# A change to a kernel

A Trainium2 kernel in raw Bass. Each change is traced through the code before it is run; then its result is given, and at the end why.

## The inputs

The reference program's inputs, by name, type and shape:

~~~text
L0_attn_x: float32 [2, 1024, 128]
L0_attn_Wq: float32 [128, 128]
L0_attn_bq: float32 [128]
L0_attn_Wk: float32 [128, 128]
L0_attn_bk: float32 [128]
L0_attn_Wv: float32 [128, 128]
L0_attn_bv: float32 [128]
L0_attn_Wp: float32 [128, 128]
L0_attn_bp: float32 [128]
L0_attn_rel_bias_table: float32 [32, 16]
L0_ffn_Wr: float32 [128, 8]
L0_ffn_norm_w: float32 [8, 128]
L0_ffn_Wg: float32 [8, 128, 256]
L0_ffn_Wu: float32 [8, 128, 256]
L0_ffn_Wd: float32 [8, 256, 128]
L0_ffn_f_norm: float32 [128]
L0_ffn_fWg: float32 [128, 64]
L0_ffn_fWu: float32 [128, 64]
L0_ffn_fWd: float32 [64, 128]
~~~

## The kernel

This version passes the check below. Parts that the changes do not touch are left out, as marked.

~~~python
from contextlib import ExitStack
import concourse.bass as bass
from concourse import mybir
F32 = mybir.dt.float32
BF16 = mybir.dt.bfloat16
U32 = mybir.dt.uint32
I32 = mybir.dt.int32
ALU = mybir.AluOpType
ACT = mybir.ActivationFunctionType
AX = mybir.AxisListType
P = 128
B, T, C = 2, 1024, 128
H, D = 16, 8
TPB = T // P
TT = B * TPB
HG = 4
NG = B * H // HG
CH = 4
NCH = TT // CH
CW = CH * P
# ... lines 21 to 27 stand in the diff
NBUF = 3
PBUF = 4
ROW = C + 4
SCALE = float(D) ** -0.5
LN_EPS, RMS_EPS = 1e-5, 1e-6
FAR = 1.0e6
BIG = 3.0e38
UNITS = [(0, 0), (0, 1), (0, 2), (0, 3), (1, 0), (1, 4), (1, 1), (1, 5), (1, 2), (1, 6), (1, 3), (1, 7)]
# ... lines 36 to 42 stand in the diff
    lo, hi = max(kt, CH * qb), min(kt + 2, CH * qb + CH)
    return (lo - CH * qb) * P, (hi - CH * qb) * P, (lo - kt) * P
NEAR = [n for n, u in enumerate(UNITS) if near(*u)[0] < near(*u)[1]]
# ... lines 46 to 81 stand in the diff
            return ctx.enter_context(nc.sbuf_tensor(name, shape, dt))
        def sem(name):
            return ctx.enter_context(nc.semaphore(name))
        q_parts = nc.dram_tensor("q_parts", [NG, 3, D, HG * T], BF16, kind="Internal")
# ... lines 86 to 88 left out
        slots = nc.dram_tensor("slots", [E_NUM * CAP, ROW], F32, kind="Internal")
        ps_slot = ctx.enter_context(nc.psum_tensor("ps_slot", [P, 2, 1024], F32))
        ps_st = ctx.enter_context(nc.psum_tensor("ps_st", [P, 3, 512], F32))
        ps_av = ctx.enter_context(nc.psum_tensor("ps_av", [P, 512], F32))
        wide = sb("wide", [P, 2 * T + 4 * P + E_NUM + TT])
        cos_t, sin_t = wide[:, 0:T], wide[:, T:2 * T]
        ident = wide[:, 2 * T:2 * T + P]
# ... lines 96 to 99 left out
        onehot = sb("onehot", [NB, 2 * NV])
        vmask = sb("vmask", [H, 2, NV])
        tab = sb("tab", [NB, H])
# ... lines 103 to 105 left out
        x_sb = sb("x_sb", [P, TT, C])
        w_attn = sb("w_attn", [P, 8, C])
        bcol = sb("bcol", [P, 2])
        bcol_perm = sb("bcol_perm", [P, 4])
        bv_row = sb("bv_row", [P, C])
        bp_row = sb("bp_row", [P, C])
# ... lines 112 to 118 stand in the diff
        v_grp = sb("v_grp", [P, NBUF, TPB, HG, VW])
        f_all = sb("f_all", [P, H * 2 * P])
        b_all = sb("b_all", [P, H * 2 * P], BF16)
        f_grp = sb("f_grp", [P, NBUF, HG, 2 * P])
        b_grp = sb("b_grp", [P, NBUF, HG, 2 * P], BF16)
        probs = sb("probs", [P, PBUF, HG, 512])
        neg_max = sb("neg_max", [P, HG, TPB])
        max_rest = sb("max_rest", [P, HG * TPB])
        max_parts = sb("max_parts", [P, 3, HG * TPB], BF16)
        max_rows = sb("max_rows", [3 * HG * TPB, P], BF16)
        y_raw = sb("y_raw", [P, 2, 512])
# ... lines 130 to 144 stand in the diff
        uT = end_a[:, TT * ROW:TT * ROW + TT * P]
        yT = [end_a[:, TT * ROW + TT * P + i * CW:TT * ROW + TT * P + (i + 1) * CW] for i in range(2)]
        x1 = end_b[:, 0:TT * C].rearrange("p (t c) -> p t c", c=C)
        fw = end_b[:, TT * C:TT * C + 2 * F4 + C]
        f_act = [end_b[:, TT * C + 2 * F4 + C + i * CW:TT * C + 2 * F4 + C + (i + 1) * CW] for i in range(2)]
        at = TT * C + 2 * F4 + C + 2 * CW
        small = end_b[:, at:at + 64 * TT]
# ... lines 152 to 171 left out
        ix8 = sb("ix8", [P, TT, 8], U32)
        sel_b = sb("sel_b", [P, TT * E_NUM], BF16)
        x_in = [sem(f"x_in{i}") for i in range(NCH)]
# ... lines 175 to 180 stand in the diff
        zeroed = sem("zeroed")
        fixed = sem("fixed")
        st_done = sem("st_done")
        mv_done = sem("mv_done")
        xn_done = sem("xn_done")
        xnT_ps = sem("xnT_ps")
        xnT_sb = sem("xnT_sb")
        qk_ps = sem("qk_ps")
        rope_half = sem("rope_half")
        rope_done = sem("rope_done")
        part_hi = sem("part_hi")
        rest_done = sem("rest_done")
        part_mid = sem("part_mid")
        part_lo = sem("part_lo")
        parts_out = [sem(f"parts_out{i}") for i in range(2)]
        v_ps = sem("v_ps")
        v_done = sem("v_done")
        bswap_ps = sem("bswap_ps")
        bswap_sb = sem("bswap_sb")
        vec_ps = sem("vec_ps")
        vec_exp = sem("vec_exp")
        vec_done = sem("vec_done")
        vec_out = sem("vec_out")
        toep_in = sem("toep_in")
        xb_done = sem("xb_done")
        stack_in = [sem(f"stack_in{i}") for i in range(NBUF)]
        slot_full = sem("slot_full")
        slot_used = sem("slot_used")
        scores = sem("scores")
        exp_done = sem("exp_done")
# ... lines 211 to 217 left out
        mrows_in = sem("mrows_in")
        masked = sem("masked")
        v_copied = sem("v_copied")
# ... lines 221 to 263 left out
        x_tiles = x.rearrange("b (t p) c -> p (b t) c", p=P)
# ... lines 265 to 270 left out
                return 24 * s
            return 26 * s - 3
        def base_parity(s):
# ... lines 274 to 300 stand in the diff
                                 bass.AP(tensor=q_parts, offset=n * (3 * HG * D * T) + a * (HG * D * T),
                                         ap=[[0, 3], [HG * T, D], [1, HG * T]])).then_inc(stack_in[buf], 16)
                sp.dma_start(k_stack[0:QK_ROWS, buf, :, :].rearrange("p g t -> p (g t)"),
                             bass.AP(tensor=k_parts, offset=n * (3 * HG * D * T),
                                     ap=[[0, 3], [HG * T, 3 * D], [1, HG * T]])).then_inc(stack_in[buf], 16)
                w = HG * 2 * P
# ... lines 307 to 317 stand in the diff
                        sp.wait_ge(near_done, NN * (s - 1))
                        sp.sem_inc(stack_free, 1)
                    load_stack((s + 1) % NG, (buf + 1) % NBUF)
# ... lines 321 to 327 stand in the diff
                    step(*a)
            sp.wait_ge(av_done, NU * NG)
            sp.wait_ge(init_out, 16 * E_NUM)
            def load_weights(e, i):
                sp.dma_start(wgu[i][:, 0:FF], Wg[bass.ds(e, 1), :, :].rearrange("a h f -> (a h) f")).then_inc(ew_in[i], 16)
                sp.dma_start(wgu[i][:, FF:2 * FF], Wu[bass.ds(e, 1), :, :].rearrange("a h f -> (a h) f")).then_inc(ew_in[i], 16)
                sp.dma_start(wdn[i], Wd[bass.ds(e, 1), :, :].rearrange("a (c p) h -> (a p) c h", p=P)).then_inc(ew_in[i], 16)
            def load_slots(e, i):
                src = slots[bass.ds(e * CAP, CAP), :].rearrange("(p j) c -> p j c", j=4)
                sp.dma_start(slot_in[i], src).then_inc(es_in[i], 16)
            load_weights(0, 0)
            load_weights(1, 1)
            sp.wait_ge(base_done, TT)
            sp.dma_start(out_tiles, x1).then_inc(base_out, 16)
            sp.wait_ge(dispatched, 2 * TT * 16)
            load_slots(0, 0)
            load_slots(1, 1)
            def expert(e, i):
                sp.wait_ge(eT_ps, e + 1)
                sp.wait_ge(ewt_done, 2 * e + 2)
                load_slots(e + 2, i)
                sp.wait_ge(eo_ps, e + 1)
                load_weights(e + 2, i)
            with sp.Fori(0, (E_NUM - 2) // 2) as k:
                for i in range(2):
# ... lines 353 to 359 stand in the diff
                src = w_attn[:, i, :].rearrange("p (n g d) -> p n d g", g=HG, d=D)
                plain = w_attn[:, 4 + i, :].rearrange("p (n d g) -> p n d g", g=HG, d=D)
                other = w_attn[:, 6 + i, :].rearrange("p (n d g) -> p n d g", g=HG, d=D)
                pool.tensor_copy(plain, src).then_inc(swapped, 1)
# ... lines 364 to 384 stand in the diff
                for r, u in enumerate(NEAR):
                    qb, kt = UNITS[u]
                    lo, hi, fo = near(qb, kt)
                    pr = probs[:, u % PBUF, :, lo:hi]
                    pool.wait_ge(exp_done, 48 * (s - 1) + HG * (u + 1))
                    if fo == 0:
                        diag = probs[:, u % PBUF, :, lo:lo + P]
                        pool.sem_inc(tile_seen, 1)
                        pool.affine_select(out=diag, in_=diag, compare_op=ALU.is_ge, fill=0.0, base=0,
                                           pattern=[[0, HG], [1, P]], channel_multiplier=-1).then_inc(masked, 1)
                        pool.wait_ge(masked, TPB * (s - 1) + kt + 1)
                    pool.tensor_tensor(pr, pr, f_grp[:, fbuf, :, fo:fo + hi - lo], ALU.mult).then_inc(near_done, 1)
# ... lines 397 to 410 left out
            def add_rows(e, i):
# ... lines 412 to 415 left out
                for j in range(4):
                    pool.indirect_dma_start(out[:, :], bass.IndirectOffsetOnAxis(ap=e_tok[:, i, j:j + 1], axis=0),
                                            e_out[i][:, j, :], None, bounds_check=B * T + CAP - 1,
                                            oob_is_err=True, compute_op=ALU.add).then_inc(added, 16)
            add_rows(0, 0)
            add_rows(1, 1)
            with pool.Fori(1, E_NUM // 2) as k:
                for i in range(2):
                    add_rows(2 * k + i, i)
# ... lines 425 to 437 stand in the diff
            act.dma_start(fn_col[:, :], f_norm.rearrange("(p a) -> p a", a=1)).then_inc(late_in, 16)
# ... lines 439 to 460 stand in the diff
                               ACT.Copy).then_inc(v_copied, 1)
            def step(s, buf, fill, prev=True, do_s=True, last=False):
                for what in plan(prev, do_s, True, last):
                    if what[0] == "M":
                        if positive(NU * (s - 2)):
# ... lines 466 to 481 stand in the diff
                        old = 2 * (s + back - 2) + qb + 1
                        if positive(old):
                            act.wait_ge(y_rcp_done, old)
                        act.activation(y_raw[:, qb, :], ps_av[:, :], ACT.Copy).then_inc(y_evac, 1)
            act.wait_ge(part_lo, 2 * NCH)
            act.wait_ge(parts_out[0], 48 * NCH)
# ... lines 488 to 494 stand in the diff
                for a in step_args(i):
                    step(*a)
            step(NG, NG % NBUF, 0, do_s=False, last=True)
            act.wait_ge(stack_in[NG % NBUF], 96 * (NG // NBUF + 1))
            act.dma_start(fw[:, 0:F4], fWg[:, :]).then_inc(fw_in, 16)
            act.dma_start(fw[:, F4:2 * F4], fWu[:, :]).then_inc(fw_in, 16)
            act.dma_start(fw[0:F4, 2 * F4:2 * F4 + C], fWd[:, :]).then_inc(fw_in, 16)
            for c in range(NCH):
# ... lines 503 to 505 left out
                act.activation(yT[c % 2], ps_slot[:, c % 2, 0:CW], ACT.Copy).then_inc(yT_sb, 1)
                act.wait_ge(uT_ps, c + 1)
                act.activation(uT[:, c * CW:(c + 1) * CW], ps_st[:, 0, :], ACT.Copy).then_inc(uT_sb, 1)
# ... lines 509 to 515 left out
            def expert(e, i):
# ... lines 517 to 520 left out
                for c in range(2):
# ... lines 522 to 524 left out
                    act.activation(tmp_g[:, c, :], ps_st[:, c, :], ACT.Gelu).then_inc(e_gelu, 1)
            act.wait_ge(f_act_done, NCH)
# ... lines 527 to 531 left out
        @block.tensor
        def _(pe):
            pe.wait_ge(t_in, 48)
# ... lines 535 to 553 stand in the diff
                        pe.wait_ge(rope_half, 4 * (c - 1) + 2 * i + 2)
                    pe.matmul(ps_slot[:, i, 0:512], w_attn[:, 4 + i, :], xnT[c % 2], start=True, stop=True)
                    pe.matmul(ps_slot[:, i, 512:1024], w_attn[:, 6 + i, :], xnT[c % 2], start=True,
                              stop=True).then_inc(qk_ps, 1)
                if c >= 1:
                    pe.wait_ge(v_done, c)
                for t in range(CH):
                    mm = pe.matmul(ps_st[:, 0, t * P:(t + 1) * P], xnT[c % 2][:, t * P:(t + 1) * P], w_attn[:, 2, :],
                                   start=True, stop=True)
                mm.then_inc(v_ps, 1)
            def s_unit(s, buf, k, slot, su):
                t, heads = SUNITS[su]
# ... lines 566 to 568 left out
                for j, g in enumerate(heads):
                    o = s_offset(t, j)
                    b0 = max(0, (t - 1) * P)
                    for lo in range(0, w, 512):
# ... lines 573 to 576 left out
                        if nlo < nhi:
                            f0 = nlo - (t - 1) * P
                            mm = pe.matmul(ps_slot[:, slot, o + nlo:o + nhi], ident_b[:, :],
                                           b_grp[:, buf, g, f0:f0 + nhi - nlo], start=False, stop=True)
                mm.then_inc(slot_full, 1)
            def step(s, buf, fill, prev=True, do_s=True, do_t=True, last=False):
                tbuf = (buf - 1) % NBUF
                k, slot = slot_base(s), base_parity(s)
# ... lines 585 to 605 stand in the diff
                        c0 = first_col(qb, kt)
                        vb = (tbuf + back) % NBUF
                        n = s - 1 + back
                        if u in NEAR:
                            pe.wait_ge(near_done, NN * n + NEAR.index(u) + 1)
                        else:
# ... lines 612 to 617 stand in the diff
                                           skip_group_check=True)
                        mm.then_inc(av_done, 1)
                    elif what[0] == "S":
                        s_unit(s, buf, k + n_slot, (slot + n_slot) % 2, what[1])
                        n_slot += 1
                    elif what[0] == "Y":
                        qb, back = what[1:]
                        pe.wait_ge(y_evac, 2 * (s - 1 + back) + qb + 1)
                        pe.wait_ge(slot_used, k + n_slot - 1)
                        for t in range(CH):
                            mm = pe.transpose(ps_slot[:, (slot + n_slot) % 2, t * P:(t + 1) * P],
                                              y_raw[:, qb, t * P:(t + 1) * P], ident)
                        mm.then_inc(slot_full, 1)
# ... lines 631 to 635 left out
                                     max_parts[:, :, :].rearrange("p a n -> p (a n)"), ident_b[:, :]).then_inc(slot_full, 1)
                        n_slot += 1
            pe.wait_ge(const_b, 3)
# ... lines 639 to 644 stand in the diff
                for a in step_args(i):
                    step(*a)
            step(NG, NG % NBUF, 0, do_s=False, last=True)
            for c in range(NCH):
# ... lines 649 to 652 left out
                for t in range(CH):
                    tile = c * CH + t
                    mm = pe.transpose(ps_slot[:, c % 2, t * P:(t + 1) * P], y_all[:, tile, :, :].rearrange("p a c -> p (a c)"), ident)
                mm.then_inc(yT_ps, 1)
# ... lines 657 to 714 left out
            def down(e, i):
# ... lines 716 to 718 left out
                for j in range(4):
                    for c in range(2):
                        mm = pe.matmul(ps_slot[:, 1, j * C:(j + 1) * C], gated[i][:, c, j * P:(j + 1) * P], wdn[i][:, c, :],
# ... lines 722 to 733 left out
                down(2 * k + 1, 1)
            gate_up(E_NUM - 1, 1)
            down(E_NUM - 2, 0)
# ... lines 737 to 743 stand in the diff
            def after(ins):
# ... lines 745 to 752 stand in the diff
                for _ in range(3):
# ... lines 754 to 780 stand in the diff
                    n = 2 * c + i
                    dve.wait_ge(qk_ps, n + 1)
                    if n >= 1:
                        dve.wait_ge(rope_done, n)
                    dve.scalar_tensor_tensor(out=rope_a, in0=ps_slot[:, i, 0:512], scalar=bcol_perm[:, i:i + 1],
                                             in1=cos_t[:, tok:tok + CW], op0=ALU.add, op1=ALU.mult).then_inc(rope_half, 1)
                    dve.scalar_tensor_tensor(out=rope_b, in0=ps_slot[:, i, 512:1024], scalar=bcol_perm[:, 2 + i:3 + i],
                                             in1=sin_t[:, tok:tok + CW], op0=ALU.add, op1=ALU.mult).then_inc(rope_half, 1)
                    dve.wait_ge(rope_half, 2 * n + 2)
# ... lines 790 to 813 stand in the diff
                for what in plan(prev, do_s, do_t, last):
                    if what[0] not in ("S", "Y", "M"):
                        continue
                    here = (slot + n_slot) % 2
                    if what[0] == "S":
                        t, heads = SUNITS[what[1]]
                        w = (t + 1) * P
                        pitch = s_offset(t, 1)
                        src = ps_slot[:, here, 0:pitch * len(heads)].rearrange("p (g w) -> p g w", w=pitch)[:, :, 0:w] \
# ... lines 823 to 846 left out
                    else:
                        qb, back = what[1:]
                        n = s - 1 + back
                        src = ps_slot[:, here, 0:512].rearrange("p (t g c) -> p t g c", t=CH, g=HG)
                        dve.wait_ge(slot_full, k + n_slot + 1)
                        dve.reciprocal(y_rcp[:, qb, :, :], src[:, :, :, D]).then_inc(y_rcp_done, 1)
                        dve.wait_ge(y_rcp_done, 2 * n + qb + 1)
                        hg = n % (H // HG)
                        dst = y_all[:, bass.ds((n // (H // HG)) * TPB + CH * qb, CH), bass.ds(hg, 1), :]
                        rc = y_rcp[:, qb, :, :].rearrange("p t (g a) -> p t g a", a=1)
                        rc = bass.AP(tensor=rc.tensor, offset=rc.offset, ap=[list(a) for a in rc.ap[:-1]] + [[0, D]])
# ... lines 858 to 864 stand in the diff
                for a in step_args(i):
                    step(*a)
            step(NG, NG % NBUF, 0, do_s=False, last=True)
            dve.wait_ge(stack_in[NG % NBUF], 96 * (NG // NBUF + 1))
# ... lines 869 to 873 left out
            dve.wait_ge(fw_in, 48)
            dve.tensor_scalar(fw[:, 0:2 * F4], fw[:, 0:2 * F4], fn_col[:, 0:1], None, ALU.mult).then_inc(fw_done, 1)
            RATIO, RINV, RMS, W1, W2, KEEP, S1, OVF, IDX1, IDX2, POS1, POS2, O1, O2, SUM, RS = range(16)
# ... lines 877 to 894 stand in the diff
                for t in range(CH):
                    tile = c * CH + t
                    dve.tensor_scalar(u_rows[:, tile, 0:C], x1[:, tile, :], mv[:, tile, 0:1],
                                      small[:, SUM * TT + tile:SUM * TT + tile + 1],
                                      ALU.subtract, ALU.mult).then_inc(u_done, 1)
# ... lines 900 to 905 left out
            dve.wait_ge(lg_ps, NCH)
            after(dve.tensor_tensor(arr8(LG), ps_st[:, 1, 0:TT * E_NUM].rearrange("p (t e) -> p t e", e=E_NUM),
                                    wide_col(arr3(RINV), E_NUM), ALU.mult))
            for t in range(TT):
                ins = dve.max(mx8[:, t, :], arr8(LG)[:, t, :])
# ... lines 911 to 1018 left out
def shape_constants():
# ... lines 1020 to 1030 left out
    wide = np.concatenate([np.cos(ang), np.sin(ang) * sign, k == m, k < m, plain, swap,
# ... lines 1032 to 1036 left out
    onehot = np.zeros((NB, 2, NV), np.float32)
    mask = np.zeros((H, 2, NV), np.float32)
    for y in range(NV):
        for v, n in ((0, y - (P - 1)), (1, 2 * P - 1 - y)):
            if n >= 0:
                onehot[bucket(n), v, y] += 1
                onehot[NB - 1, v, y] -= 1
                mask[:, v, y] = 1 - v
            else:
                mask[:, v, y] = -1e30 * v
# ... lines 1047 to 1053 stand in the diff
def kernel(**inputs):
    import numpy as _np
    import concourse.bacc as _bacc
    from concourse import mybir as _mybir
# ... lines 1058 to 1060 left out
    for name, a in [(n, inputs[n]) for n in _INS] + list(shape_constants().items()):
        a = _np.ascontiguousarray(a)
        arrays[f"in_{name}_dram"] = a
        args.append(nc.dram_tensor(f"in_{name}_dram", a.shape, _mybir.dt.from_np(a.dtype), kind="ExternalInput").ap())
    args.append(nc.dram_tensor("out_0_dram", (B * T + CAP, C), _mybir.dt.float32, kind="ExternalOutput").ap())
# ... lines 1066 to 1068 left out
~~~

## The check

Each version is built for the chip and then run in the instruction-level simulator with its race detector on. The run must end, and the outputs must be finite and agree with the reference within bounds. A version can fail by a data race, a semaphore race, a deadlock, NaN or inf, wrong values, a read of memory that it has not written, or a refusal by the build. The simulator fills memory that was never written with NaN and refuses most reads of bytes that still belong to an earlier tile.

## Change 1, to the kernel above

~~~diff
--- before.py
+++ after.py
@@ -21,7 +21,7 @@
 NB = 32
 NV = 3 * P
 QK_ROWS = 9 * D
-M_ROW = 96
+M_ROW = QK_ROWS
 ST_ROWS = M_ROW + 3
 VW = 32
 E_NUM, FF, F4, CAP = 8, 256, 64, 512
@@ -36,7 +36,7 @@
 NU = len(UNITS)
 SUNITS = [(0, (0, 1, 2, 3))] + [(t, hs) for t in (1, 2, 3) for hs in ((0, 1), (2, 3))] \
     + [(t, (g,)) for t in (4, 5, 6, 7) for g in range(HG)]
-S_AT = [3, 3, 3, 3, 3, 3, 3, 2]
+S_HEAD, S_SPAN = 2, 0.85
 def first_col(qb, kt):
     return max(0, kt - CH * qb) * P
 def near(qb, kt):
@@ -46,36 +46,52 @@
 NN = len(NEAR)
 def s_offset(t, k):
     return k * (t + 1) * P if t < 2 else k * 512
+def exp_plan(prev, last):
+    out = []
+    for u in range(NU):
+        w = 512 - first_col(*UNITS[u])
+        if u == 0 and prev:
+            out.append((("AV", NU - 2, -1), 256))
+        out += [(("ST", u, g), w) for g in range(HG)]
+        if u == 1 and prev:
+            out += [(("AV", NU - 1, -1), 256), (("EVAC", 1, -1), 0)]
+        if u >= 2:
+            out.append((("AV", u - 2, 0), 2 * (512 - first_col(*UNITS[u - 2]))))
+        if u == 5:
+            out.append((("EVAC", 0, 0), 0))
+        if u == 2 and prev:
+            out.append((("Y", 1, -1), 256))
+        if u == 7:
+            out.append((("Y", 0, 0), 256))
+    if last:
+        out += [(("AV", NU - 2, 0), 0), (("AV", NU - 1, 0), 0), (("EVAC", 1, 0), 0), (("Y", 1, 0), 0)]
+    return out
+def s_columns(su):
+    t, heads = SUNITS[su]
+    return len(heads) * (t + 1) * P
 def plan(prev, do_s, do_t, last):
-    out, su = [], 0
-    for u in range(NU):
-        if do_t:
-            out.append(("ST", u))
-        if u < 2 and prev:
-            out.append(("AV", NU - 2 + u, -1))
-        if u >= 2 and do_t:
-            out.append(("AV", u - 2, 0))
-        if u == 1 and prev:
-            out.append(("EVAC", 1, -1))
-        if u == 5 and do_t:
-            out.append(("EVAC", 0, 0))
-        if u == 2 and prev:
-            out.append(("Y", 1, -1))
-        if do_s and u < len(S_AT):
-            for _ in range(S_AT[u]):
-                out.append(("S", su))
-                su += 1
-        if u == 7 and do_t:
-            out.append(("Y", 0, 0))
-        if u == 10 and do_s:
+    work = exp_plan(prev, last) if do_t else []
+    out, su, at, done = [], 0, 0, 0
+    total = max(1, sum(w for _, w in work))
+    s_rest = sum(s_columns(k) for k in range(S_HEAD, len(SUNITS)))
+    turned = not do_s
+    for item, w in work + [(None, 0)]:
+        while do_s and su < len(SUNITS) and (item is None or su < S_HEAD or done / s_rest * S_SPAN <= at / total):
+            out.append(("S", su))
+            if su >= S_HEAD:
+                done += s_columns(su)
+            su += 1
+        if not turned and (item is None or (su == len(SUNITS) and at / total > S_SPAN + 0.08)):
             out.append(("M",))
-    if last:
-        out += [("AV", NU - 2, 0), ("AV", NU - 1, 0), ("EVAC", 1, 0), ("Y", 1, 0)]
+            turned = True
+        if item:
+            out.append(item)
+            at += w
     return out
 def positive(v):
     return not isinstance(v, int) or v > 0
 def layer_kernel(nc, x, Wq, bq, Wk, bk, Wv, bv, Wp, bp, table, Wr, norm_w, Wg, Wu, Wd, f_norm,
-                 fWg, fWu, fWd, c_wide, c_onehot, c_mask, c_rows, out):
+                 fWg, fWu, fWd, c_wide, c_onehot, c_mask, c_rows, c_ones, out):
     ctx = ExitStack()
     with ctx:
         def sb(name, shape, dt=F32):
@@ -112,7 +128,7 @@
         stats = sb("stats", [P, TT, 6])
         mv = sb("mv", [P, TT, 2])
         rstd = sb("rstd", [P, TT])
-        newton = sb("newton", [P, 2 * CH])
+        newton = sb("newton", [P, 2, TT])
         q_stack = sb("q_stack", [P, NBUF, HG, T], BF16)
         k_stack = sb("k_stack", [P, NBUF, HG, T], BF16)
         v_all = sb("v_all", [P, NG, TPB * HG * D])
@@ -130,15 +146,16 @@
         y_rcp = sb("y_rcp", [P, 2, CH, HG])
         y_all = sb("y_all", [P, TT, H // HG, HG * D])
         pro = probs[:, :, :, :].rearrange("p a b c -> p (a b c)")
-        xn = pro[:, 0:CW].rearrange("p (t c) -> p t c", t=CH)
-        xnT = [pro[:, CW * (1 + i):CW * (2 + i)] for i in range(2)]
-        rope_a, rope_b = pro[:, 3 * CW:4 * CW], pro[:, 4 * CW:5 * CW]
-        qk_f = [pro[:, (5 + i) * CW:(6 + i) * CW] for i in range(2)]
-        qk_rest = [pro[:, (7 + i) * CW:(8 + i) * CW] for i in range(2)]
-        part_f = [pro[:, (9 + 2 * i) * CW:(11 + 2 * i) * CW].bitcast(BF16).rearrange("p (a n) -> p a n", n=CW)
-                  for i in range(2)]
-        g_sb = pro[0:H, 13 * CW:13 * CW + NV]
-        r_sb = pro[0:H, 14 * CW:14 * CW + NV // 2].bitcast(BF16)
+        xn = [pro[:, i * CW:(i + 1) * CW].rearrange("p (t c) -> p t c", t=CH) for i in range(2)]
+        xnT = [pro[:, CW * (2 + i):CW * (3 + i)] for i in range(2)]
+        rope_a, rope_b = pro[:, 4 * CW:5 * CW], pro[:, 5 * CW:6 * CW]
+        qk_f = [pro[:, (6 + i) * CW:(7 + i) * CW] for i in range(2)]
+        qk_rest = [pro[:, (8 + i) * CW:(9 + i) * CW] for i in range(2)]
+        w = 3 * CW // 2
+        part_f = [[pro[:, 10 * CW + (2 * i + j) * w:10 * CW + (2 * i + j + 1) * w].bitcast(BF16)
+                   .rearrange("p (a n) -> p a n", n=CW) for j in range(2)] for i in range(2)]
+        g_sb = y_raw[0:H, 0, 0:NV]
+        r_sb = y_raw[0:H, 1, 0:NV // 2].bitcast(BF16)
         end_a = q_stack[:, :, :, :].rearrange("p a b c -> p (a b c)").bitcast(F32)
         end_b = k_stack[:, :, :, :].rearrange("p a b c -> p (a b c)").bitcast(F32)
         u_rows = end_a[:, 0:TT * ROW].rearrange("p (t c) -> p t c", c=ROW)
@@ -175,6 +192,8 @@
         w_in = sem("w_in")
         c_in = sem("c_in")
         t_in = sem("t_in")
+        rope_in = sem("rope_in")
+        ones_in = sem("ones_in")
         late_in = sem("late_in")
         const_b = sem("const_b")
         swapped = sem("swapped")
@@ -274,27 +293,31 @@
             return slot_base(s) % 2 if isinstance(s, int) else 1
         @block.sync
         def _(sp):
-            for c in range(NCH):
+            sp.dma_start(x_sb[:, 0:CH, :], x_tiles[:, 0:CH, :]).then_inc(x_in[0], 16)
+            for i, w in enumerate((Wq, Wk, Wv, Wp)):
+                sp.dma_start(w_attn[:, i, :], w[:, :]).then_inc(w_in, 16)
+            for c in range(1, NCH):
                 sp.dma_start(x_sb[:, c * CH:(c + 1) * CH, :], x_tiles[:, c * CH:(c + 1) * CH, :]).then_inc(x_in[c], 16)
-                if c == 0:
-                    for i, w in enumerate((Wq, Wk, Wv, Wp)):
-                        sp.dma_start(w_attn[:, i, :], w[:, :]).then_inc(w_in, 16)
-            for c in range(NCH):
+            sp.dma_start(k_stack[M_ROW:M_ROW + 3, :, :, :].rearrange("p a b c -> p (a b c)").bitcast(F32),
+                         c_ones[:, :]).then_inc(ones_in, 16)
+            def store_parts(c):
                 for i, dst in enumerate((q_parts, k_parts)):
                     sp.wait_ge(part_lo, 2 * c + i + 1)
                     for a in range(3):
                         n0, tok = (c // 2) * 4, (c % 2) * CW
                         ap = bass.AP(tensor=dst, offset=(n0 * 3 + a) * HG * D * T + tok,
                                      ap=[[3 * HG * D * T, 4], [T, HG * D], [1, CW]])
-                        sp.dma_start(ap, part_f[i][:, a, :]).then_inc(parts_out[i], 16)
+                        sp.dma_start(ap, part_f[i][c % 2][:, a, :]).then_inc(parts_out[i], 16)
             sp.wait_ge(vec_done, 2)
             for dst, vec in ((r_vec, r_sb), (g_vec, g_sb)):
                 src = bass.AP(tensor=vec.tensor, offset=vec.offset, ap=[list(vec.ap[0]), [0, P], [1, NV]])
                 sp.dma_start(dst[:, :, :], src).then_inc(vec_out, 16)
+            store_parts(0)
             sp.wait_ge(vec_out, 32)
             for dst, vec in ((b_all, r_vec), (f_all, g_vec)):
                 src = bass.AP(tensor=vec, offset=P - 1, ap=[[NV - 1, P], [P * NV, H], [1, 2 * P]])
                 sp.dma_start(dst[:, :].rearrange("p (h c) -> p h c", h=H), src).then_inc(toep_in, 16)
+            store_parts(1)
             def load_stack(n, buf):
                 for a in range(3):
                     sp.dma_start(q_stack[24 * a:24 * a + 24, buf, :, :].rearrange("p g t -> p (g t)"),
@@ -307,11 +330,15 @@
                 for dst, src in ((b_grp, b_all), (f_grp, f_all)):
                     sp.dma_start(dst[:, buf, :, :].rearrange("p g c -> p (g c)"),
                                  src[:, bass.ds((n % (H // HG)) * w, w)]).then_inc(stack_in[buf], 16)
-            sp.wait_ge(parts_out[0], NCH * 48)
-            sp.wait_ge(parts_out[1], NCH * 48)
-            sp.wait_ge(fixed, 2)
+            sp.wait_ge(parts_out[0], 2 * 48)
+            sp.wait_ge(parts_out[1], 2 * 48)
             sp.wait_ge(toep_in, 32)
             load_stack(0, 0)
+            load_stack(1, 1)
+            store_parts(2)
+            store_parts(3)
+            sp.wait_ge(parts_out[0], 4 * 48)
+            sp.wait_ge(parts_out[1], 4 * 48)
             def step(s, buf, fill, more=True):
                 if more:
                     if positive(48 * (s - 1)):
@@ -321,7 +348,7 @@
                 sp.wait_ge(mrows_sb, s + 1)
                 sp.dma_start(q_stack[M_ROW:M_ROW + 3, buf, :, :].rearrange("a g (t p) -> a (g t) p", p=P),
                              max_rows[:, :]).then_inc(mrows_in, 16)
-            step(0, 0, 0)
+            step(0, 0, 0, more=False)
             step(1, 1, 0)
             with sp.Fori(0, 2) as i:
                 for a in step_args(i):
@@ -353,7 +380,6 @@
                     expert(2 * k + i, i)
         @block.gpsimd
         def _(pool):
-            zero_views = [st[:, :, :, :].rearrange("p a b c -> p (a b c)").bitcast(F32) for st in (q_stack, k_stack)]
             pool.memset(ones_b[:, :], 1.0).then_inc(const_b, 1)
             pool.wait_ge(w_in, 64)
             for i in range(2):
@@ -364,21 +390,23 @@
                 for a in range(2):
                     d0, d1 = a * D // 2, (1 - a) * D // 2
                     pool.tensor_copy(other[:, :, d0:d0 + D // 2, :], src[:, :, d1:d1 + D // 2, :]).then_inc(swapped, 1)
-            for v in zero_views:
-                pool.memset(v, 0.0).then_inc(zeroed, 1)
             pool.memset(v_grp[:, :, :, :, :], 0.0).then_inc(zeroed, 1)
-            pool.wait_ge(zeroed, 3)
+            pool.wait_ge(zeroed, 1)
             pool.memset(v_grp[:, :, :, :, D:D + 1], 1.0).then_inc(fixed, 1)
-            pool.wait_ge(fixed, 1)
-            pool.memset(k_stack[M_ROW:M_ROW + 3, :, :, :], 1.0).then_inc(fixed, 1)
-            pool.wait_ge(fixed, 2)
             for c in range(NCH):
                 for i in range(2):
                     pool.wait_ge(part_hi, 2 * c + i + 1)
-                    pool.tensor_tensor(qk_rest[i], qk_f[i], part_f[i][:, 0, :], ALU.subtract).then_inc(rest_done, 1)
+                    if c >= 1:
+                        pool.wait_ge(part_lo, 2 * (c - 1) + i + 1)
+                    pool.tensor_tensor(qk_rest[i], qk_f[i], part_f[i][c % 2][:, 0, :], ALU.subtract).then_inc(rest_done, 1)
                 for i in range(2):
                     pool.wait_ge(part_mid, 2 * c + i + 1)
-                    pool.tensor_tensor(part_f[i][:, 2, :], qk_rest[i], part_f[i][:, 1, :], ALU.subtract).then_inc(part_lo, 1)
+                    pool.tensor_tensor(part_f[i][c % 2][:, 2, :], qk_rest[i], part_f[i][c % 2][:, 1, :],
+                                       ALU.subtract).then_inc(part_lo, 1)
+            pool.wait_ge(late_in, 64)
+            pool.wait_ge(xn_done, TT)
+            bp_all = bass.AP(tensor=bp_row, offset=0, ap=[[C, P], [0, TT], [1, C]])
+            pool.tensor_tensor(x_sb[:, :, :], x_sb[:, :, :], bp_all, ALU.add).then_inc(xb_done, 1)
             def step(s, buf, fill):
                 fbuf = (buf - 1) % NBUF
                 pool.wait_ge(stack_in[fbuf], 96 * (fill + 1))
@@ -425,13 +453,14 @@
             pool.wait_ge(added, 64 * E_NUM)
         @block.scalar
         def _(act):
-            act.dma_start(wide[:, :], c_wide[:, :]).then_inc(c_in, 16)
+            act.dma_start(wide[:, 2 * T:], c_wide[:, 2 * T:]).then_inc(c_in, 16)
             act.dma_start(bcol[:, 0:1], bq.rearrange("(p a) -> p a", a=1)).then_inc(c_in, 16)
             act.dma_start(bcol[:, 1:2], bk.rearrange("(p a) -> p a", a=1)).then_inc(c_in, 16)
-            act.dma_start(bv_row[:, :], bass.AP(tensor=bv.tensor, offset=0, ap=[[0, P], [1, C]])).then_inc(c_in, 16)
             act.dma_start(onehot[:, :], c_onehot[:, :]).then_inc(t_in, 16)
+            act.dma_start(tab[:, :], table[:, :]).then_inc(t_in, 16)
             act.dma_start(vmask[:, :, :], c_mask[:, :, :]).then_inc(t_in, 16)
-            act.dma_start(tab[:, :], table[:, :]).then_inc(t_in, 16)
+            act.dma_start(wide[:, 0:2 * T], c_wide[:, 0:2 * T]).then_inc(rope_in, 16)
+            act.dma_start(bv_row[:, :], bass.AP(tensor=bv.tensor, offset=0, ap=[[0, P], [1, C]])).then_inc(rope_in, 16)
             act.dma_start(bp_row[:, :], bass.AP(tensor=bp.tensor, offset=0, ap=[[0, P], [1, C]])).then_inc(late_in, 16)
             act.dma_start(e_norm[:, :], norm_w.rearrange("e h -> h e"), allow_slow_non_contiguous=True).then_inc(late_in, 16)
             act.dma_start(router[:, :], Wr[:, :]).then_inc(late_in, 16)
@@ -439,22 +468,25 @@
             for e in range(E_NUM):
                 act.dma_start(slots[e * CAP:(e + 1) * CAP, :], c_rows[:, :]).then_inc(init_out, 16)
             act.dma_start(out[B * T:B * T + CAP, :], c_rows[:, 0:C]).then_inc(trash_out, 16)
-            for c in range(NCH):
+            def copy_xnT(c):
                 act.wait_ge(xnT_ps, c + 1)
                 if c >= 2:
                     act.wait_ge(v_ps, c - 1)
                 act.activation(xnT[c % 2], ps_av[:, :], ACT.Copy).then_inc(xnT_sb, 1)
-                if c == 0:
-                    act.wait_ge(vec_ps, 2)
-                    act.activation(g_sb, ps_st[0:H, 1, 0:NV], ACT.Exp, scale=SCALE).then_inc(vec_exp, 1)
+            act.wait_ge(vec_ps, 2)
+            act.activation(g_sb, ps_st[0:H, 1, 0:NV], ACT.Exp, scale=SCALE).then_inc(vec_exp, 1)
+            copy_xnT(0)
+            for c in range(NCH):
+                if c + 1 < NCH:
+                    copy_xnT(c + 1)
                 for i in range(2):
                     act.wait_ge(rope_done, 2 * c + i + 1)
-                    if c >= 1:
-                        act.wait_ge(parts_out[i], 48 * c)
-                    act.activation(part_f[i][:, 0, :], qk_f[i], ACT.Copy).then_inc(part_hi, 1)
+                    if c >= 2:
+                        act.wait_ge(parts_out[i], 48 * (c - 1))
+                    act.activation(part_f[i][c % 2][:, 0, :], qk_f[i], ACT.Copy).then_inc(part_hi, 1)
                 for i in range(2):
                     act.wait_ge(rest_done, 2 * c + i + 1)
-                    act.activation(part_f[i][:, 1, :], qk_rest[i], ACT.Copy).then_inc(part_mid, 1)
+                    act.activation(part_f[i][c % 2][:, 1, :], qk_rest[i], ACT.Copy).then_inc(part_mid, 1)
             def copy_v(n, buf):
                 act.activation(v_grp[:, buf, :, :, 0:D],
                                v_all[:, bass.ds(n, 1), :].rearrange("p a (t g d) -> p (a t) g d", g=HG, d=D),
@@ -466,16 +498,15 @@
                             act.wait_ge(av_done, NU * (s - 2))
                         copy_v(s, buf)
                     if what[0] == "ST":
-                        u = what[1]
+                        u, g = what[1:]
                         qb, kt = UNITS[u]
                         c0 = first_col(qb, kt)
-                        if u >= PBUF or positive(NU * (s - 1)):
+                        if g == 0 and (u >= PBUF or positive(NU * (s - 1))):
                             act.wait_ge(av_done, NU * (s - 1) + u - PBUF + 1)
-                        for g in range(HG):
-                            n = HG * u + g
-                            act.wait_ge(scores, 48 * (s - 1) + n + 1)
-                            act.activation(probs[:, u % PBUF, g, c0:512], ps_st[:, n % 3, c0:512], ACT.Exp,
-                                           scale=SCALE).then_inc(exp_done, 1)
+                        n = HG * u + g
+                        act.wait_ge(scores, 48 * (s - 1) + n + 1)
+                        act.activation(probs[:, u % PBUF, g, c0:512], ps_st[:, n % 3, c0:512], ACT.Exp,
+                                       scale=SCALE).then_inc(exp_done, 1)
                     if what[0] == "EVAC":
                         qb, back = what[1:]
                         act.wait_ge(av_done, NU * (s + back) - (NU - 4 if qb == 0 else 0))
@@ -488,7 +519,7 @@
             act.wait_ge(parts_out[1], 48 * NCH)
             act.wait_ge(vec_out, 32)
             act.wait_ge(v_done, NCH)
-            act.wait_ge(fixed, 2)
+            act.wait_ge(fixed, 1)
             copy_v(0, 0)
             step(1, 1, 0, prev=False)
             with act.Fori(0, 2) as i:
@@ -535,19 +566,23 @@
             for v in range(2):
                 pe.matmul(ps_st[0:H, 1 + v, 0:NV], tab[:, :], onehot[:, v * NV:(v + 1) * NV],
                           start=True, stop=True).then_inc(vec_ps, 1)
-            pe.wait_ge(c_in, 64)
+            pe.wait_ge(c_in, 48)
             for i in range(2):
                 mm = pe.matmul(ps_st[:, 0, 2 * i:2 * i + 2], swap[:, i * P:(i + 1) * P], bcol[:, :], start=True, stop=True)
             mm.then_inc(bswap_ps, 1)
             pe.wait_ge(swapped, 6)
             pe.wait_ge(bswap_sb, 1)
-            for c in range(NCH):
+            def turn_xn(c):
                 pe.wait_ge(xn_done, CH * (c + 1))
                 if c >= 1:
                     pe.wait_ge(xnT_sb, c)
                 for t in range(CH):
-                    mm = pe.transpose(ps_av[:, t * P:(t + 1) * P], xn[:, t, :], ident)
+                    mm = pe.transpose(ps_av[:, t * P:(t + 1) * P], xn[c % 2][:, t, :], ident)
                 mm.then_inc(xnT_ps, 1)
+            turn_xn(0)
+            for c in range(NCH):
+                if c + 1 < NCH:
+                    turn_xn(c + 1)
                 pe.wait_ge(xnT_sb, c + 1)
                 for i in range(2):
                     if c >= 1:
@@ -585,21 +620,19 @@
                 n_slot = 0
                 if do_s:
                     pe.wait_ge(stack_in[buf], 96 * (fill + 1))
-                if do_t:
-                    pe.wait_ge(mrows_in, 16 * s)
-                    pe.wait_ge(v_copied, s)
                 for what in plan(prev, do_s, do_t, last):
                     if what[0] == "ST":
-                        u = what[1]
+                        u, g = what[1:]
                         qb, kt = UNITS[u]
                         c0 = first_col(qb, kt)
-                        for g in range(HG):
-                            n = HG * u + g
-                            if n >= 3 or positive(48 * (s - 1)):
-                                pe.wait_ge(exp_done, 48 * (s - 1) + n - 2)
-                            pe.matmul(ps_st[:, n % 3, c0:512], k_stack[0:ST_ROWS, tbuf, g, kt * P:(kt + 1) * P],
-                                      q_stack[0:ST_ROWS, tbuf, g, qb * 512 + c0:qb * 512 + 512],
-                                      start=True, stop=True).then_inc(scores, 1)
+                        n = HG * u + g
+                        if n == 0:
+                            pe.wait_ge(mrows_in, 16 * s)
+                        if n >= 3 or positive(48 * (s - 1)):
+                            pe.wait_ge(exp_done, 48 * (s - 1) + n - 2)
+                        pe.matmul(ps_st[:, n % 3, c0:512], k_stack[0:ST_ROWS, tbuf, g, kt * P:(kt + 1) * P],
+                                  q_stack[0:ST_ROWS, tbuf, g, qb * 512 + c0:qb * 512 + 512],
+                                  start=True, stop=True).then_inc(scores, 1)
                     elif what[0] == "AV":
                         u, back = what[1:]
                         qb, kt = UNITS[u]
@@ -612,6 +645,8 @@
                             pe.wait_ge(exp_done, 48 * n + HG * (u + 1))
                         if u in (0, 4) and positive(2 * n + (u == 4)):
                             pe.wait_ge(y_evac, 2 * n + (1 if u == 4 else 0))
+                        if u == 0:
+                            pe.wait_ge(v_copied, n + 1)
                         for g in range(HG):
                             mm = pe.matmul(ps_av[32 * g:32 * g + VW, c0:512], v_grp[:, vb, kt, g, :],
                                            probs[:, u % PBUF, g, c0:512], start=(u in (0, 4)), stop=(u in (3, 11)),
@@ -639,6 +674,7 @@
             pe.wait_ge(rope_half, 4 * NCH)
             pe.wait_ge(v_done, NCH)
             pe.wait_ge(vec_done, 2)
+            pe.wait_ge(ones_in, 16)
             step(0, 0, 0, prev=False, do_t=False)
             step(1, 1, 0, prev=False)
             with pe.Fori(0, 2) as i:
@@ -737,7 +773,7 @@
             down(E_NUM - 1, 1)
         @block.vector
         def _(dve):
-            dve.wait_ge(c_in, 64)
+            dve.wait_ge(c_in, 48)
             dve.tensor_copy(ident_b[:, :], ident).then_inc(const_b, 1)
             dve.tensor_copy(below_b[:, :], below).then_inc(const_b, 1)
             own = [0]
@@ -745,8 +781,8 @@
                 own[0] += 1
                 ins.then_inc(in_order, 1)
                 dve.wait_ge(in_order, own[0])
-            def rsqrt(dst, src, eps):
-                v, t = newton[:, 0:CH], newton[:, CH:2 * CH]
+            def rsqrt(dst, src, eps, n):
+                v, t = newton[:, 0, 0:n], newton[:, 1, 0:n]
                 after(dve.tensor_scalar(v, src, eps, None, ALU.add))
                 after(dve.tensor_scalar(dst.bitcast(U32), v.bitcast(U32), 1, None, ALU.logical_shift_right))
                 after(dve.tensor_scalar(dst.bitcast(I32), dst.bitcast(I32), -1.0, float(0x5F3759DF), ALU.mult, ALU.add))
@@ -754,27 +790,39 @@
                     after(dve.tensor_tensor(t, dst, dst, ALU.mult))
                     after(dve.scalar_tensor_tensor(out=t, in0=t, scalar=-0.5, in1=v, op0=ALU.mult, op1=ALU.mult))
                     after(dve.scalar_tensor_tensor(out=dst, in0=t, scalar=1.5, in1=dst, op0=ALU.add, op1=ALU.mult))
-            def norm_stats(src, c, n):
-                for t in range(CH):
-                    dve.bn_stats(stats[:, c * CH + t, :], src[:, c * CH + t, :]).then_inc(st_done, 1)
-                dve.wait_ge(st_done, CH * (n + 1))
-                for t in range(CH):
-                    dve.bn_aggr(mv[:, c * CH + t, :], stats[:, c * CH + t, :]).then_inc(mv_done, 1)
-                dve.wait_ge(mv_done, CH * (n + 1))
-                rsqrt(rstd[:, c * CH:(c + 1) * CH], mv[:, c * CH:(c + 1) * CH, 1], LN_EPS)
-            def ln1(c):
-                dve.wait_ge(x_in[c], 16)
-                norm_stats(x_sb, c, c)
-                if c >= 1:
-                    dve.wait_ge(xnT_ps, c)
+            stat_count = [0]
+            def norm_stats(src, tiles):
+                for t in tiles:
+                    dve.bn_stats(stats[:, t, :], src[:, t, :]).then_inc(st_done, 1)
+                stat_count[0] += len(tiles)
+                dve.wait_ge(st_done, stat_count[0])
+                for t in tiles:
+                    dve.bn_aggr(mv[:, t, :], stats[:, t, :]).then_inc(mv_done, 1)
+                dve.wait_ge(mv_done, stat_count[0])
+                r = slice(tiles[0], tiles[-1] + 1)
+                rsqrt(rstd[:, r], mv[:, r, 1], LN_EPS, len(tiles))
+            def normalise(c):
+                if c >= 2:
+                    dve.wait_ge(xnT_ps, c - 1)
                 for t in range(CH):
                     tile = c * CH + t
-                    dve.tensor_scalar(xn[:, t, :], x_sb[:, tile, :], mv[:, tile, 0:1], rstd[:, tile:tile + 1],
+                    dve.tensor_scalar(xn[c % 2][:, t, :], x_sb[:, tile, :], mv[:, tile, 0:1], rstd[:, tile:tile + 1],
                                       ALU.subtract, ALU.mult).then_inc(xn_done, 1)
-            ln1(0)
+            dve.wait_ge(x_in[0], 16)
+            norm_stats(x_sb, range(CH))
+            normalise(0)
+            dve.wait_ge(vec_exp, 1)
+            dve.wait_ge(t_in, 48)
+            dve.tensor_tensor(g_sb, g_sb, vmask[:, 0, :], ALU.mult).then_inc(vec_done, 1)
+            dve.tensor_tensor(r_sb, ps_st[0:H, 2, 0:NV], vmask[:, 1, :], ALU.add).then_inc(vec_done, 1)
+            for c in range(1, NCH):
+                dve.wait_ge(x_in[c], 16)
+            norm_stats(x_sb, range(CH, TT))
+            normalise(1)
             dve.wait_ge(bswap_ps, 1)
             dve.tensor_copy(bcol_perm[:, :], ps_st[:, 0, 0:4]).then_inc(bswap_sb, 1)
             dve.wait_ge(bswap_sb, 1)
+            dve.wait_ge(rope_in, 32)
             for c in range(NCH):
                 tok = (c % 2) * CW
                 for i in range(2):
@@ -790,24 +838,14 @@
                     if c >= 1:
                         dve.wait_ge(rest_done, 2 * (c - 1) + i + 1)
                     dve.tensor_tensor(qk_f[i], rope_a, rope_b, ALU.add).then_inc(rope_done, 1)
-                    if c + 1 < NCH and i == 0:
-                        ln1(c + 1)
-                    if c == 0 and i == 1:
-                        dve.wait_ge(vec_exp, 1)
-                        dve.tensor_tensor(g_sb, g_sb, vmask[:, 0, :], ALU.mult).then_inc(vec_done, 1)
-                        dve.wait_ge(vec_ps, 2)
-                        dve.tensor_tensor(r_sb, ps_st[0:H, 2, 0:NV], vmask[:, 1, :], ALU.add).then_inc(vec_done, 1)
+                if c + 2 < NCH:
+                    normalise(c + 2)
                 dve.wait_ge(v_ps, c + 1)
-                for t in range(CH):
-                    tile = c * CH + t
-                    b, kt = tile // TPB, tile % TPB
-                    dst = v_all[:, b * 4:b * 4 + 4, kt * HG * D:(kt + 1) * HG * D]
-                    ins = dve.tensor_tensor(dst, ps_st[:, 0, t * P:(t + 1) * P].rearrange("p (n c) -> p n c", n=4),
-                                            bv_row[:, :].rearrange("p (n c) -> p n c", n=4), ALU.add)
-                ins.then_inc(v_done, 1)
-            dve.wait_ge(late_in, 64)
-            for t in range(TT):
-                dve.tensor_tensor(x_sb[:, t, :], x_sb[:, t, :], bp_row[:, :], ALU.add).then_inc(xb_done, 1)
+                b, kt = c // 2, (c % 2) * CH
+                dst = v_all[:, b * 4:b * 4 + 4, kt * HG * D:(kt + CH) * HG * D].rearrange("p n (t c) -> p t n c", t=CH)
+                dve.tensor_tensor(dst, ps_st[:, 0, :].rearrange("p (t n c) -> p t n c", t=CH, n=4),
+                                  bass.AP(tensor=bv_row, offset=0, ap=[[C, P], [0, CH], [HG * D, 4], [1, HG * D]]),
+                                  ALU.add).then_inc(v_done, 1)
             def step(s, buf, fill, prev=True, do_s=True, do_t=True, last=False):
                 k, slot = slot_base(s), base_parity(s)
                 n_slot, n_max = 0, 0
@@ -858,7 +896,6 @@
                         dve.tensor_tensor(dst.rearrange("p t a (g d) -> p t (a g) d", g=HG), src[:, :, :, 0:D], rc,
                                           ALU.mult).then_inc(slot_used, 1)
                     n_slot += 1
-            dve.wait_ge(xb_done, TT)
             step(0, 0, 0, prev=False, do_t=False)
             step(1, 1, 0, prev=False)
             with dve.Fori(0, 2) as i:
@@ -877,18 +914,19 @@
             EXPS, ONE1, ONE2, LG = 16, 25, 33, 41
             for c in range(NCH):
                 dve.wait_ge(pr_ps, c + 1)
+                dve.wait_ge(xb_done, 1)
                 dve.tensor_tensor(x1[:, c * CH:(c + 1) * CH, :],
                                   ps_slot[:, c % 2, 512:1024].rearrange("p (t c) -> p t c", t=CH),
                                   x_sb[:, c * CH:(c + 1) * CH, :], ALU.add).then_inc(x1_done, 1)
                 dve.wait_ge(x1_done, c + 1)
-                norm_stats(x1, c, NCH + c)
+                norm_stats(x1, range(c * CH, (c + 1) * CH))
                 r = slice(c * CH, (c + 1) * CH)
                 var = mv[:, r, 1]
                 after(dve.tensor_tensor(small[:, RINV * TT:(RINV + 1) * TT][:, r], rstd[:, r], rstd[:, r], ALU.mult))
                 after(dve.tensor_tensor(small[:, RATIO * TT:(RATIO + 1) * TT][:, r],
                                         small[:, RINV * TT:(RINV + 1) * TT][:, r], var, ALU.mult))
-                rsqrt(small[:, RMS * TT:(RMS + 1) * TT][:, r], small[:, RATIO * TT:(RATIO + 1) * TT][:, r], RMS_EPS)
-                dve.tensor_tensor(small[:, RINV * TT:(RINV + 1) * TT][:, r], newton[:, 0:CH],
+                rsqrt(small[:, RMS * TT:(RMS + 1) * TT][:, r], small[:, RATIO * TT:(RATIO + 1) * TT][:, r], RMS_EPS, CH)
+                dve.tensor_tensor(small[:, RINV * TT:(RINV + 1) * TT][:, r], newton[:, 0, 0:CH],
                                   small[:, RMS * TT:(RMS + 1) * TT][:, r], ALU.mult)
                 after(dve.tensor_tensor(small[:, SUM * TT:(SUM + 1) * TT][:, r], rstd[:, r],
                                         small[:, RMS * TT:(RMS + 1) * TT][:, r], ALU.mult))
@@ -1047,7 +1085,8 @@
     rows = np.zeros((CAP, ROW), np.float32)
     rows[:, C + 2] = -1
     rows[:, C + 3] = B * T + np.arange(CAP)
-    return {"c_wide": wide, "c_onehot": onehot.reshape(NB, 2 * NV), "c_mask": mask, "c_rows": rows}
+    ones = np.full((3, NBUF * HG * T // 2), 0x3F803F80, np.uint32).view(np.float32)
+    return {"c_wide": wide, "c_onehot": onehot.reshape(NB, 2 * NV), "c_mask": mask, "c_rows": rows, "c_ones": ones}
 _INS = ["L0_attn_x", "L0_attn_Wq", "L0_attn_bq", "L0_attn_Wk", "L0_attn_bk", "L0_attn_Wv", "L0_attn_bv",
         "L0_attn_Wp", "L0_attn_bp", "L0_attn_rel_bias_table", "L0_ffn_Wr", "L0_ffn_norm_w", "L0_ffn_Wg",
         "L0_ffn_Wu", "L0_ffn_Wd", "L0_ffn_f_norm", "L0_ffn_fWg", "L0_ffn_fWu", "L0_ffn_fWd"]
~~~

### Trace

1. Hunks in order.
- Constants: `M_ROW` goes from 96 to 72, so `ST_ROWS` is 75. `S_AT` becomes `S_HEAD, S_SPAN`. `plan` is rebuilt with one "ST" item per head, a new `c_ones` input appears, and `newton` is `[P, 2, TT]`.
- Scratch: `xn` gets two buffers, `part_f` gets two per tensor, and `g_sb`/`r_sb` move to `y_raw`. `rope_in` and `ones_in` are new.
- SP: DMA order changes, and `store_parts(c)` is split round the toeplitz DMAs. `load_stack(0,0)` and `load_stack(1,1)` come before chunks 2 and 3.
- Pool: the stack memsets go, `part_lo` waits are added, and the `bp_row` add moves here.
- ACT: DMA split, `copy_xnT` one chunk ahead, and the `parts_out` wait changes.
- PE: `turn_xn` one chunk ahead, `mrows_in` and `v_copied` waits moved, `ones_in` wait added.
- DVE: stats for chunks 1 to 3 at once, `normalise`, one V add per chunk, `xb_done` wait moved. Host: `ones` array.

2. Sizes. `pro` holds 4*4*512 = 8192 floats. `part_f` starts at 5120, with four pieces of 768 floats, ending at 8192 exactly. Each piece is 1536 bf16 = 3*512. `g_sb` is 384 floats of a 512 row, and `r_sb` is 192 floats. `c_ones` is 3 by 3*4*1024/2 = 6144 floats, which matches the bitcast rows. `0x3F803F80` is two bf16 ones. The argument order, `c_rows, c_ones, out`, matches the dictionary order.

3. Stack rows. Are all 75 rows written before the "ST" matmul? Rows 0 to 71 come from `load_stack`, k rows 72 to 74 from `c_ones` (`pe.wait_ge(ones_in, 16)`), and q rows 72 to 74 from the max-row DMA (`mrows_in`, 16*s, taken at n == 0). Rows 75 and up are no longer read by this matmul. `load_stack` never touches the k ones. The start at partition 72 is used only by DMAs. Whether omitted tail lines read an unwritten part of `end_a` or `end_b` cannot be seen.

4. New plan and slot counts. "S" items number 1 + 6 + 16 = 23. Step 0 has 23 + M = 24, which is `24 * s` at s = 1. Step 1, with `prev=False`, adds `Y 0`: 25, total 49 = 26*2 - 3. Steps 2 to 7 add both Ys: 26. All engines that walk the plan call the same function. AV(10,-1) now precedes ST(0,0), and its probs come from the previous step, so nothing circular arises. `v_copied` is waited for at AV u = 0 as n + 1, and ACT's copy sits at the earlier step's M or before the steps. The ring of four probs is still guarded by `av_done` at g == 0.

5. Prologue progress. DVE does chunk 0, then waits for `vec_exp`. PE's table matmuls need only `t_in`, and ACT runs Exp before `copy_xnT(0)`. PE's `turn_xn(1)` needs `xn_done` 8 and `xnT_sb` 1, both reachable. `turn_xn(2)` needs 12, given by `normalise(2)` after rope of chunk 0, which waits only for `xnT_ps` 1. `copy_xnT(2)` waits for `v_ps` 1, produced before PE's `turn_xn(2)`. `copy_xnT(3)` waits for `v_ps` 2. No cycle shows. The `xn` reuse is closed by `dve.wait_ge(xnT_ps, c - 1)`.

6. `y_raw` scratch: ACT's first EVAC comes after `act.wait_ge(vec_out, 32)`, the full count of the two DMAs that read it. For `x_sb`, Pool waits `late_in` 64 (four DMAs) and `xn_done` 16, after every DVE read of the statistics and normalising; DVE later waits `xb_done` 1. The broadcast operands are SBUF, legal for Pool. `v_all` gets `bv_row` after `rope_in` 32. `ps_st` bank 0 is freed by `bswap_sb`.

7. `part_f` reuse. Chunk 2 reuses piece `[i][0]`, read by the three DMAs of `store_parts(0)`. ACT has `if c >= 2: act.wait_ge(parts_out[i], 48 * (c - 1))`, so it waits for 48. Which increments can form that 48? `store_parts(0)` adds 3*16 to `parts_out[0]`. SP then executes `sp.wait_ge(vec_out, 32)`, issues two toeplitz DMAs and calls `store_parts(1)`, whose three DMAs add to the same `parts_out[0]`. Between the two calls SP has no wait on `parts_out`.

8. Does some other line hold `store_parts(1)` back? It waits for `part_lo` 3 and 4. These need ACT's chunk 1 copies, which use piece `[i][1]` and have no `parts_out` wait since c = 1. Pool's new wait at c = 1 is `part_lo` 1 and 2, not a DMA completion. `vec_out` covers other DMAs. So six DMAs can be outstanding on `parts_out[0]` when ACT waits for 48 at c = 2. In the old code ACT waited for 48*c before chunk c's copy, so stores of chunk 1 could not issue before all of chunk 0's had landed; that chain is gone.

9. Does SP's issue order save it? The Trainium skill's DMA page says completion is not FIFO per issuing engine, and that when DMAs in flight share a semaphore, a later one's engine completions can fill the count before the earlier one has landed. Increments from chunk 1 can stand in for a missing one of chunk 0. ACT would then overwrite `part_f[0][0]` while a store may still read it, so the semaphore race also leaves the bytes unordered. The same holds for `parts_out[1]`.

10. Other partial waits. SP waits 2*48 before `load_stack(0, 0)`, and `store_parts(2)` is behind it, so 96 is the full total of issued DMAs. ACT's c = 3 wait for 96 is likewise unambiguous, as store 2 issues only after SP saw 96. Final waits take 192, the total. DRAM groups 0 to 3 are filled by chunks 0 and 1, and groups 0 and 1 are all that is loaded early. Only the c = 2 wait is exposed.

11. Weighing. The shapes, slot counts, `M_ROW` move and prologue order hold on the printed lines. The one fault is the wait for 48 at c = 2, where increments from chunks 0 and 1 mix on one semaphore. It exists structurally on every schedule, since no ordering line exists, and it comes before the attention steps. The ensuing buffer overlap would be a data race, but the ambiguous wait precedes it. The forecast is a semaphore race on `parts_out`.

Verdict before the run: it fails with a semaphore race (chance of passing: 14 in 100).

### Result

The version failed with a semaphore race.

~~~text
SemaphoreRace: Activation (I-964) waits for semaphore $126 parts_out0 >= 48, which can be met by SP (I-65) (incremented it to 16), SP (I-66) (incremented it to 32), SP (I-67) (incremented it to 48) and also by SP (I-76) (incremented it to 64), SP (I-77) (incremented it to 80), SP (I-78) (incremented it to 96): on hardware the wait may pass after either.
~~~

## Trying a fix

Steps 7 to 9 found this. I-964 is ACT's `48 * (c - 1)` wait at c = 2 on `parts_out0`; I-65 to I-67 are `store_parts(0)`, I-76 to I-78 `store_parts(1)`. SP must see 48 on both `parts_out` semaphores before chunk 1's stores, keeping the double buffers.

~~~diff
--- before.py
+++ after.py
@@ -318,4 +318,6 @@
                 src = bass.AP(tensor=vec, offset=P - 1, ap=[[NV - 1, P], [P * NV, H], [1, 2 * P]])
                 sp.dma_start(dst[:, :].rearrange("p (h c) -> p h c", h=H), src).then_inc(toep_in, 16)
+            sp.wait_ge(parts_out[0], 48)
+            sp.wait_ge(parts_out[1], 48)
             store_parts(1)
             def load_stack(n, buf):
~~~

Chunk 1's increments are now ordered after the 48 that ACT counts, on both semaphores. Chunks 2 and 3 are already issued after SP sees 96, so ACT's wait for 96 holds, and the final wait for 192 takes the full total. The new waits need only six issued DMAs, so they add no cycle, and no space is used. The remaining risk is a second fault behind the first, likely in the rebuilt plan or in left-out lines that use the moved rows or `xb_done`. Chance of passing: 80 in 100.

The patched version passed the check.

The run confirms that the two waits remove the race on both `parts_out` semaphores and that no second fault shows in the simulator; the patched version was not run on a chip. The patch cures the fault but adds more order than needed: chunk 1's stores no longer overlap chunk 0's, though both `part_f` halves stay. "SP must see 48" is too strong: a semaphore per half, split at `parts_out` and with the counts of the other waits on it set to match, would also serve.

## Why change 1 failed

The deciding rule is that a wait for a count of DMA increments is safe from an uncounted DMA increment only if that increment is ordered after the wait or after the increments it counted. The message applies it, and the Trainium skill's DMA page gives the hardware reason. Before the change, `if c >= 1: act.wait_ge(parts_out[i], 48 * c)` held each chunk's copies, and so its stores, until the previous chunk's stores had landed. By the same page a chip could be harmed: ACT could overwrite `part_f[0][0]` while chunk 0's store still reads it (not run).

The trace in hindsight. The forecast was right. Steps 7 to 9 decided it, and they hold. The patched version settles for the simulator the doubts closed in steps 3 to 6: stack rows, slot counts, prologue order and `y_raw` scratch, all unchanged by the repair. Step 3's remark on `end_a` and `end_b` rested on left-out lines. Step 10 cleared the other waits correctly, and the patch leaves them as they were.

To carry over. When a staging buffer is doubled and the wait before its reuse is relaxed by one round, check whether stores of both halves can be in flight on one DMA semaphore; if so, the count for the older half can be met by the newer one.
